# A change to a kernel

A Trainium2 kernel in raw Bass. Each change is traced through the code before it is run; then its result is given, and at the end why.

## The inputs

From the reference program:

~~~python
kernel_name = 'mk_decoder_postln_d2_seqx_r4_7dc2b3'
~~~

The reference program's inputs, by name, type and shape:

~~~text
x: float32 [8, 256, 512]
ctx_1024: float32 [8, 256, 256]
mask_BxS2_bf1: bool [8, 256]
L0_attn_wq: float32 [512, 512]
L0_attn_wk: float32 [512, 512]
L0_attn_wv: float32 [512, 512]
L0_attn_wo: float32 [512, 512]
L0_xattn_Wq: float32 [512, 512]
L0_xattn_bq: float32 [512]
L0_xattn_Wk: float32 [256, 512]
L0_xattn_bk: float32 [512]
L0_xattn_Wv: float32 [256, 512]
L0_xattn_bv: float32 [512]
L0_xattn_Wkv_dca: float32 [256, 1024]
L0_xattn_bkv_dca: float32 [1024]
L0_xattn_qn_w: float32 [32]
L0_xattn_qn_b: float32 [32]
L0_xattn_kn_w: float32 [32]
L0_xattn_kn_b: float32 [32]
L0_xattn_kn_dca_w: float32 [32]
L0_xattn_kn_dca_b: float32 [32]
L0_xattn_Wo: float32 [512, 512]
L0_xattn_bo: float32 [512]
L0_ffn_W_g: float32 [2048, 512]
L0_ffn_W_u: float32 [2048, 512]
L0_ffn_W_d: float32 [512, 2048]
L1_attn_Wq: float32 [512, 2048]
L1_attn_bq: float32 [2048]
L1_attn_Wk: float32 [512, 128]
L1_attn_bk: float32 [128]
L1_attn_Wv: float32 [512, 128]
L1_attn_bv: float32 [128]
L1_attn_Wo: float32 [2048, 512]
L1_attn_bo: float32 [512]
L1_xattn_Wq: float32 [512, 2048]
L1_xattn_Wk: float32 [256, 1024]
L1_xattn_Wv: float32 [256, 1024]
L1_xattn_Wo: float32 [2048, 512]
L1_ffn_w_fc: float32 [2048, 512]
L1_ffn_w_proj: float32 [512, 2048]
~~~

## The kernel

This version passes the check below. Parts that the changes do not touch are left out, as marked.

~~~python
from contextlib import ExitStack
import numpy as np
import concourse.bass as bass
from concourse import mybir
F32 = mybir.dt.float32
F32R = mybir.dt.float32r
BF16 = mybir.dt.bfloat16
I32 = mybir.dt.int32
U8 = mybir.dt.uint8
ALU = mybir.AluOpType
ACT = mybir.ActivationFunctionType
AX = mybir.AxisListType
RED = bass.bass_isa.ReduceOp
P = 128
B, S, D = 8, 256, 512
KD = D // P
QT = S // P
C = 256
KC = C // P
# ... lines 20 to 23 left out
class Batch:
    def __init__(self, c, i=None, pairs=0):
        self.c, self.i, self.pairs = c, i, pairs
    def plus(self, d):
        return Batch(self.c + d, self.i, self.pairs)
    @property
    def parity(self):
        return self.c % 2
    @property
    def turn(self):
        return self.c // B
    @property
    def members(self):
        return [self.c + 2 * k for k in range(self.pairs)] if self.i is not None else [self.c]
    def affine(self, values, waited=True):
        if self.i is None or len(values) == 1:
            return values[0]
        slope = values[-1] - values[-2]
        base = max(v - slope * k for k, v in enumerate(values))
        assert base > 0 or not waited, values
        return base + self.i * slope if slope else base
    def columns(self, scale, shift, size):
        at = (scale * (self.c % B) + shift) * size
        if self.i is None:
            return slice(at, at + size)
# ... lines 49 to 59 stand in the diff
        self.place = {r: {} for r in rings}
        self.before = {r: {} for r in rings}
        self.buffer = {r: {} for r in rings}
        total = {e: 0 for e in events}
        for b, jobs in self.slots:
            local = {r: 0 for r in rings}
            number = {r: sum(job[0] in kinds for job in jobs) for r, (_, kinds) in rings.items()}
            for job in jobs:
                key = (job[0], b + job[1], *job[2:])
                for e, weight in events.items():
                    w = weight.get(job[0], 0)
                    w = w(key[1] // B) if callable(w) else w
# ... lines 72 to 86 left out
    def done(self, event, batch, kind, *args):
        got = [self.count[event].get((kind, m, *args)) for m in batch.members]
        if all(g is None for g in got):
            return None
        assert None not in got, (event, kind, args, got)
        return batch.affine(got)
# ... lines 93 to 98 left out
    def freed(self, ring, event, batch, kind, *args, of=None):
        keys = [self.before[ring][(kind, m, *args)] for m in batch.members]
        if keys[0] is None and batch.i is None:
            return None
        if of is not None:
            keys = [None if k is None else of(k) for k in keys]
        got = [0 if k is None else self.count[event][k] for k in keys]
        value = batch.affine(got)
        return None if isinstance(value, int) and value == 0 else value
    def walk(self, eng, do):
# ... lines 109 to 120 stand in the diff
        for job in self.epilogue:
            do(job, Batch(B * len(self.firsts) - 1 + job[1]))
def nonzero(value):
    return not isinstance(value, int) or value > 0
def passes(hi_lo_a, hi_lo_b):
    (ah, al), (bh, bl) = hi_lo_a, hi_lo_b
    return [(ah, bh), (ah, bl), (al, bh)]
def split_high(eng, out, in_, scale=1.0):
    return eng.activation(out, in_, ACT.Copy, scale=scale)
def split_low(eng, out, in_, high, scale=1.0):
    if scale == 1.0:
        return eng.tensor_tensor(out, in_, high.bitcast(F32), ALU.subtract)
    return eng.scalar_tensor_tensor(out, in_, scale, high.bitcast(F32), ALU.mult, ALU.subtract)
def inverse_root_column(eng, linked, n, half, root, tmp):
    eng.tensor_scalar(root.bitcast(I32), half.bitcast(I32), -0.5, RSQRT_SEED, ALU.mult, ALU.add).then_inc(linked, 1)
    for step in range(3):
        eng.wait_ge(linked, n + 2 * step + 1)
        eng.tensor_scalar(tmp, root, root, half, ALU.mult, ALU.mult).then_inc(linked, 1)
# ... lines 139 to 142 left out
def norm_statistics(eng, linked, n, y, st, eps):
# ... lines 144 to 148 left out
    eng.tensor_scalar(st[:, 8:9], st[:, 7:8], eps, 0.5, ALU.add, ALU.mult).then_inc(linked, 1)
    eng.wait_ge(linked, n + 3)
    return eng.tensor_scalar(st[:, 9:10].bitcast(I32), st[:, 8:9].bitcast(I32), -0.5, POSITIVE_SEED, ALU.mult, ALU.add)
def newton_root(eng, rooting, n, half, root, tmp, three_halves):
    for step in range(3):
        if step:
            eng.wait_ge(rooting, n + 4 * step)
        eng.tensor_tensor(tmp, root, half, ALU.mult).then_inc(rooting, 1)
        eng.wait_ge(rooting, n + 4 * step + 1)
        eng.tensor_tensor(tmp, tmp, root, ALU.mult).then_inc(rooting, 1)
        eng.wait_ge(rooting, n + 4 * step + 2)
        eng.tensor_tensor(tmp, three_halves, tmp, ALU.subtract).then_inc(rooting, 1)
        eng.wait_ge(rooting, n + 4 * step + 3)
        ins = eng.tensor_tensor(root, root, tmp, ALU.mult)
        if step < 2:
            ins.then_inc(rooting, 1)
# ... lines 165 to 168 left out
def norm_apply(eng, y, out, st):
    return eng.tensor_scalar(out, y, st[:, 6:7], st[:, 9:10], ALU.subtract, ALU.mult)
def add_head(eng, out, probs, values):
    for kt, (high, low) in enumerate(probs):
# ... lines 173 to 180 left out
def step_lists(number, lags, batch_jobs, front):
# ... lines 182 to 192 left out
    def slot(prev, nxt):
        return [job for s in range(number) for job in step(s, prev, nxt)]
    tail = [job for s in range(number, max(batch_jobs) + 1) for job in step(s, False, False)]
    prologue = [(k[0], 0, *k[1:]) for s in sorted(front) for k in front[s]]
    return prologue, slot(False, True), slot(True, True), slot(True, False), tail
def prepare_transposed(nc, g, name, w, sources, behind):
    loaded = [g.sem(f"{name}_w{n}_loaded") for n in range(len(sources))]
    turned, high, low = g.sem(name + "_w_turned"), g.sem(name + "_w_high"), g.sem(name + "_w_low")
    tiles = [(n, it) for n in range(len(sources)) for it in range(KD)]
    with nc.sbuf_tensor(name + "_raw", [P, len(sources), KD, D], F32) as raw, nc.Block() as block:
        @block.sync
        def _(eng):
            for n, src in enumerate(sources):
                eng.dma_start(raw[:, n, :, :], src.rearrange("(o p) i -> p o i", p=P)).then_inc(loaded[n], 16)
# ... lines 207 to 209 left out
        def _(eng):
            for k, (n, it) in enumerate(tiles):
                if it == 0:
                    eng.wait_ge(loaded[n], 16)
# ... lines 214 to 218 left out
                ins.then_inc(turned, 1)
        @block.scalar
        def _(eng):
            for k, (n, it) in enumerate(tiles):
                eng.wait_ge(turned, k + 1)
                split_high(eng, w[n][0][:, it, :], g.R[:, k % g.NR, :]).then_inc(high, 1)
# ... lines 225 to 229 left out
def self_attention_0(nc, g, x, wq, wk, wv, wo):
    H, HD = 16, 32
# ... lines 232 to 235 left out
    NS = 4 * NU
# ... lines 237 to 239 left out
    front = {0: [("xload",)], 3: [("xt", 0)], 4: [("xt", 1)], 5: [("q", 0)], 8: [("q", 1)], 9: [("k", 0)], 10: [("k", 1)],
             12: [("v", 0)], 13: [("v", 1)]}
    prologue, first, middle, last, tail = step_lists(NS, lags, tile_jobs, front)
    ring = ("xt", "q", "k", "v", "pt", "at", "out")
    halves = ("xt", "q", "k", "v", "pt", "at")
    plan = Plan(
        prologue, first, middle, last, tail,
        events={"full": dict.fromkeys(ring, 1), "high": dict.fromkeys(halves, 1), "low": dict.fromkeys(ring, 1),
                "score": {"score": 1}, "max": {"max": 1}, "exp": {"exp": 1}, "av": {"av": 1},
                "norm": {"norm": 1}, "copied": {"xload": 1}, "stats": {"out": 1}, "rooting": {"out": POOL_ROOT_STEPS},
                "root": {"out": 1}, "link": {"norm": 3, "out": STATISTICS_STEPS, "fin": 1}},
        rings={"R": (g.NR, ring), "P": (NP, {"exp": lambda u, r: 4 * u + r}), "T": (NT, {"pt": lambda u, r: 4 * u + r}), "S": (3, {"score": score_bank})})
    with ExitStack() as mem:
        def sb(name, shape, dt=F32):
            return mem.enter_context(nc.sbuf_tensor("a0_" + name, shape, dt))
        def pair(name, shape):
            return sb(name + "_hi", shape, F32R), sb(name + "_lo", shape, F32R)
        w_q, w_k, w_v, w_o = w = [pair(n, [P, KD, D]) for n in ("wq", "wk", "wv", "wo")]
# ... lines 258 to 263 left out
        xT = pair("xT", [P, KD, S])
# ... lines 265 to 274 left out
        st = sb("st", [P, 12])
        rden = sb("rden", [P, H])
        full, high, low = g.sem("a0_bank_full"), g.sem("a0_high_split"), g.sem("a0_bank_done")
        scored, maxed, exped = g.sem("a0_scores_ready"), g.sem("a0_max_ready"), g.sem("a0_probs_ready")
        added, normed = g.sem("a0_heads_added"), g.sem("a0_heads_ready")
        copied, linked = g.sem("a0_x_copied"), g.sem("a0_link")
        gathered, rooting, rooted = g.sem("a0_variance_ready"), g.sem("a0_root_steps"), g.sem("a0_root_ready")
        block = mem.enter_context(nc.Block())
        @block.tensor
        def _(eng):
            def do(job, b):
# ... lines 286 to 342 left out
                if kind == "av":
# ... lines 344 to 347 left out
                    if gr == 0 and r == 0:
                        eng.wait_ge(low, plan.done("low", b, "v", 1))
                        prev = plan.done("norm", b, "norm", 0) if qt else plan.done("norm", b.plus(-1), "norm", 1)
# ... lines 351 to 471 left out
def sum_products(eng, out, steps, start=True, stop=True):
# ... lines 473 to 475 left out
def prepare_natural(nc, g, name, loads, centred, splits, prefetched=None, behind=((), ())):
    ready, high, low = [g.sem(f"{name}_w_{n}") for n in ("centred", "high", "low")]
    loaded = prefetched or g.sem(name + "_w_loaded")
# ... lines 479 to 516 left out
def cross_attention_0(nc, g, ctx, a):
    H, HD, NDCA = 16, 32, 16
# ... lines 519 to 525 left out
    NS = 4 * NU
# ... lines 527 to 533 left out
    front = {0: [("load",), ("copy", 0), ("yt",)], 2: [("k", 0)], 3: [("xt", 0), ("copy", 1)], 4: [("kn", 0)], 5: [("k", 1)],
             6: [("kt", 0)], 7: [("kn", 1), ("xt", 1)], 8: [("kt", 1)], 10: [("q", 0)], 11: [("q", 1)], 12: [("qn", 0)],
             13: [("qt", 0), ("qn", 1)], 14: [("v", 0)], 15: [("v", 1)]}
    prologue, first, middle, last, tail = step_lists(NS, lags, batch_jobs, front)
# ... lines 538 to 540 left out
    plan = Plan(
        prologue, first, middle, last, tail,
        events={"full": dict.fromkeys(ring, 1), "high": dict.fromkeys(halves, 1), "low": dict.fromkeys(ring, 1),
                "score": {"score": 1}, "max": {"max": 1}, "exp": {"exp": 1}, "av": {"av": 1},
                "norm": {"norm": 1}, "copied": {"copy": 1}, "loaded": {"load": 16},
                "square": {"q": 1, "k": 1}, "normal": {"qn": 1, "kn": 1}, "affine": {"qt": 1, "kt": 1},
# ... lines 547 to 550 left out
    with ExitStack() as mem:
        def sb(name, shape, dt=F32):
            return mem.enter_context(nc.sbuf_tensor("x0_" + name, shape, dt))
        def pair(name, shape):
            return sb(name + "_hi", shape, F32R), sb(name + "_lo", shape, F32R)
        w_q, w_o = pair("wq", [P, KD, D]), pair("wo", [P, KD, D])
        w_k, w_v, w_dk, w_dv = (pair(n, [P, KC, D]) for n in ("wk", "wv", "wdk", "wdv"))
# ... lines 558 to 564 left out
        yT = pair("yT", [P, KC, S])
        ydT = pair("ydT", [P, KC, P])
        with ExitStack() as raws:
# ... lines 568 to 602 left out
            filled, scaled, stacked = g.sem("x0_constants"), g.sem("x0_norms_scaled"), g.sem("x0_bias_stacked")
# ... lines 604 to 631 left out
        xT = pair("xT", [P, KD, S])
# ... lines 633 to 646 left out
        st = [sb(f"st{t}", [P, 12]) for t in range(QT)]
        rden = sb("rden", [P, H])
        full, high, low = g.sem("x0_bank_full"), g.sem("x0_high_split"), g.sem("x0_bank_done")
        scored, maxed, exped = g.sem("x0_scores_ready"), g.sem("x0_max_ready"), g.sem("x0_probs_ready")
        added, normed = g.sem("x0_heads_added"), g.sem("x0_heads_ready")
        copied, loaded, linked = g.sem("x0_x_copied"), g.sem("x0_ctx_loaded"), g.sem("x0_link")
        squared, affined = g.sem("x0_squares_ready"), g.sem("x0_affine_ready")
        gathered, rooting, rooted = g.sem("x0_variance_ready"), g.sem("x0_root_steps"), g.sem("x0_root_ready")
# ... lines 655 to 673 left out
        def _(eng):
            def do(job, b):
# ... lines 676 to 684 left out
                if kind in ("q", "k"):
                    eng.wait_ge(gathered, plan.done("stats", b, kind, *a))
                    half, root, tmp = (hst[kind + str(a[0])][:, n, :] for n in range(3))
# ... lines 688 to 704 left out
        def _(eng):
            def do(job, b):
# ... lines 707 to 762 left out
                if kind == "av":
# ... lines 764 to 766 left out
                    if gr == 0 and r == 0:
                        eng.wait_ge(low, plan.done("low", b, "v", 1))
                        prev = plan.done("norm", b, "norm", 0) if qt else plan.done("norm", b.plus(-1), "norm", 1)
# ... lines 770 to 807 left out
        def _(eng):
            def do(job, b):
                kind, a = job[0], job[2:]
                if kind in ("qt", "kt"):
# ... lines 812 to 818 left out
                    for lo_c, hi_c, wb, n in cols:
                        ins = eng.activation(dst[:, :, lo_c:hi_c], src[:, :, lo_c:hi_c], ACT.Identity,
                                             scale=wb[:, n:n + 1], bias=wb[:, n + 1:n + 2])
# ... lines 822 to 858 left out
        def _(eng):
            def do(job, b):
# ... lines 861 to 866 left out
                if kind in ("q", "k"):
                    eng.wait_ge(squared, plan.done("square", b, kind, *a))
                    n = plan.start("link", b, 1, kind, *a)
                    half, root = (hst[kind + str(a[0])][:, n, :] for n in range(2))
# ... lines 871 to 932 left out
def prepare_signs(nc, g, w_gate, w_up, w_down, gateT, upT, downT):
    NBUF = 3
    HT = 4 * KD
    chunks = [(w, c) for w in range(3) for c in range(4)]
    loaded = [g.sem(f"f0_w_loaded{i}") for i in range(NBUF)]
    positive, signed = g.sem("f0_w_positive"), g.sem("f0_w_signed")
    turned, copied = g.sem("f0_w_turned"), g.sem("f0_w_copied")
# ... lines 940 to 995 left out
def ternary_ffn_0(nc, g, w_gate, w_up, w_down, prefetch):
    HT = 4 * KD
    LAG = 3
    NP = 4
    def slot(prev, nxt):
        jobs = []
        for m in range(HT):
            jobs.append(("up", 0, m))
            if m:
                jobs.append(("hid", 0, m - 1))
            if m >= LAG:
                jobs.append(("down", 0, m - LAG))
            if prev and m in (1, 2):
                jobs.append(("fin", -1, m - 1))
            if prev and m in (4, 5):
                jobs.append(("apply", -1, m - 4))
            if nxt and m in (6, 7):
                jobs.append(("ln", 1, m - 6))
            if nxt and m in (9, 11):
                jobs.append(("round", 1, (m - 9) // 2))
            if nxt and m in (12, 14):
                jobs.append(("qt", 1, (m - 12) // 2))
        jobs.append(("hid", 0, HT - 1))
        return jobs + [("down", 0, m) for m in range(HT - LAG, HT)]
# ... lines 1020 to 1022 left out
    plan = Plan(
        [("ln", 0, 0), ("ln", 0, 1), ("round", 0, 0), ("round", 0, 1), ("qt", 0, 0), ("qt", 0, 1)],
        slot(False, True), slot(True, True), slot(True, False),
        [("fin", 0, 0), ("fin", 0, 1), ("apply", 0, 0), ("apply", 0, 1)],
        events={"full": dict.fromkeys(ring, 1), "free": dict.fromkeys(frees, 1), "quant": {"round": 1},
                "turned": {"qt": 1}, "z": {"up": 1}, "silu": {"up": 1}, "high": {"hid": 1}, "low": {"hid": 1},
# ... lines 1029 to 1035 left out
    with ExitStack() as mem:
        def sb(name, shape, dt=F32):
            return mem.enter_context(nc.sbuf_tensor("f0_" + name, shape, dt))
# ... lines 1039 to 1054 left out
        st = {n: [sb(f"st_{n}{t}", [P, 12]) for t in range(QT)] for n in ("ln", "fin")}
        full, free, quantised = g.sem("f0_bank_full"), g.sem("f0_bank_free"), g.sem("f0_x_rounded")
        turned, zed, silued = g.sem("f0_x_turned"), g.sem("f0_gate_scaled"), g.sem("f0_gate_ready")
        high, low, downed = g.sem("f0_high_split"), g.sem("f0_low_split"), g.sem("f0_down_added")
        summed, linked, filled = g.sem("f0_sum_ready"), g.sem("f0_link"), g.sem("f0_ones_filled")
        gathered, rooting, rooted = g.sem("f0_variance_ready"), g.sem("f0_root_steps"), g.sem("f0_root_ready")
# ... lines 1061 to 1209 left out
        self.loads, self.loaded = loads, g.sem(name + "_w_loaded")
# ... lines 1211 to 1221 left out
def self_attention_1(nc, g, w, prefetch):
    NHEADS, HD = 16, 128
    SCALE = 1.0 / HD
    def slot(prev, nxt):
        p, n = (lambda *j: [j] if prev else []), (lambda *j: [j] if nxt else [])
        return (n("load", 1) + [("score", 0), ("max", 0)] + n("xt", 1, 0) + p("av", -1) + n("xt", 1, 1) + [("exp", 0)]
                + p("out", -1, 0) + n("kq", 1) + p("out", -1, 1) + [("scale", 0)] + n("v", 1) + p("fin", -1, 0)
                + [("pt", 0)] + p("fin", -1, 1))
    ring = ("xt", "kq", "v", "pt", "av", "out")
    halves = ("xt", "kq", "v", "pt", "av")
    plan = Plan(
        [("load", 0), ("xt", 0, 0), ("xt", 0, 1), ("kq", 0), ("v", 0)], slot(False, True), slot(True, True),
        slot(True, False), [("av", 0), ("out", 0, 0), ("out", 0, 1), ("fin", 0, 0), ("fin", 0, 1)],
        events={"full": dict.fromkeys(ring, 1), "high": dict.fromkeys(halves, 1), "low": dict.fromkeys(ring, 1),
                "score": {"score": 1}, "max": {"max": 1}, "exp": {"exp": 1}, "scaled": {"scale": 1},
                "copied": {"load": 1}, "link": {"max": 1, "scale": 1, "out": STATISTICS_STEPS, "fin": 1},
                "stats": {"out": 1}, "rooting": {"out": POOL_ROOT_STEPS}, "root": {"out": 1}},
        rings={"R": (4, ring)})
    with ExitStack() as mem:
        def sb(name, shape, dt=F32):
            return mem.enter_context(nc.sbuf_tensor("a1_" + name, shape, dt))
        def pair(name, shape):
            return sb(name + "_hi", shape, F32R), sb(name + "_lo", shape, F32R)
        w_k, w_v, w_o = pair("wk", [P, KD, HD]), pair("wv", [P, KD, HD]), pair("wo", [P, D])
# ... lines 1246 to 1264 left out
        xT = pair("xT", [P, KD, S])
# ... lines 1266 to 1272 left out
        st = [sb(f"st{t}", [P, 12]) for t in range(QT)]
        full, high, low = g.sem("a1_bank_full"), g.sem("a1_high_split"), g.sem("a1_bank_done")
        scored, maxed, exped = g.sem("a1_scores_ready"), g.sem("a1_max_ready"), g.sem("a1_exp_ready")
        scaled, copied, linked = g.sem("a1_probs_ready"), g.sem("a1_x_copied"), g.sem("a1_link")
        gathered, rooting, rooted = g.sem("a1_variance_ready"), g.sem("a1_root_steps"), g.sem("a1_root_ready")
# ... lines 1278 to 1291 left out
        def _(eng):
            def do(job, b):
# ... lines 1294 to 1337 left out
                if kind == "out":
                    eng.wait_ge(low, plan.done("low", b, "av"))
# ... lines 1340 to 1355 left out
        def _(eng):
            def do(job, b):
                kind, a = job[0], job[2:]
                if kind == "load":
                    if (count := plan.done("full", b.plus(-2), "xt", 1)) is not None:
                        eng.wait_ge(full, count)
                    eng.activation(xs[b.parity][:, :, :].rearrange("p t d -> p (t d)"),
                                   g.x[:, b.columns(1, 0, QT * D)], ACT.Copy).then_inc(copied, 1)
                if kind in halves:
# ... lines 1365 to 1370 left out
                    ins.then_inc(high, 1)
                if kind == "exp":
                    eng.wait_ge(maxed, plan.done("max", b, "max"))
# ... lines 1374 to 1376 left out
                    ins.then_inc(exped, 1)
            plan.walk(eng, do)
        @block.vector
        def _(eng):
            def do(job, b):
                kind, a = job[0], job[2:]
                if kind in halves:
                    eng.wait_ge(high, plan.done("high", b, kind, *a))
# ... lines 1385 to 1390 left out
                if kind == "max":
                    eng.wait_ge(scored, plan.done("score", b, "score"))
# ... lines 1393 to 1396 left out
                    eng.tensor_scalar(nmax[:, :], nmax[:, :], SCALE, None, ALU.mult).then_inc(maxed, 1)
                if kind == "scale":
                    eng.wait_ge(exped, plan.done("exp", b, "exp"))
# ... lines 1400 to 1405 left out
                    ins.then_inc(scaled, 1)
                if kind == "out":
# ... lines 1408 to 1411 left out
                    eng.tensor_tensor(x_tile, g.R[:, plan.buf("R", b, "out", t), :], x_tile, ALU.add).then_inc(low, 1)
                    eng.wait_ge(low, plan.done("low", b, "out", t))
                    eng.tensor_copy(st[t][:, 11:12], g.three_halves[:, :])
                    norm_statistics(eng, linked, n, x_tile, st[t], 1e-5).then_inc(gathered, 1)
                if kind == "fin":
                    t, = a
                    x_tile = g.x[:, b.columns(QT, t, D)]
                    eng.wait_ge(rooted, plan.done("root", b, "out", t))
                    norm_apply(eng, x_tile, x_tile, st[t]).then_inc(linked, 1)
            plan.walk(eng, do)
class RawProjections(Prefetch):
    def __init__(self, nc, g, mem, wq, wk, wv, wo, heads=4, kv_heads=2):
        super().__init__(g, "x1", [])
        self.sources, self.q_width, self.kv_width = (wq, wk, wv, wo), heads * P, kv_heads * P
        self.q, self.o, self.k, self.v = (mem.enter_context(nc.sbuf_tensor("x1_raw_" + n, shape, F32)) for n, shape in (
            ("q", [P, KD, heads * P]), ("o", [P, heads, D]), ("k", [P, KC, kv_heads * P]), ("v", [P, KC, kv_heads * P])))
        self.loads = self.of_turn(0)
    def of_turn(self, turn):
        wq, wk, wv, wo = self.sources
        qcols = slice(turn * self.q_width, (turn + 1) * self.q_width)
        kcols = slice(turn * self.kv_width, (turn + 1) * self.kv_width)
        tiles = "(k p) n -> p k n"
        return [(self.q[:, :, :], wq[:, qcols].rearrange(tiles, p=P)), (self.k[:, :, :], wk[:, kcols].rearrange(tiles, p=P)),
                (self.v[:, :, :], wv[:, kcols].rearrange(tiles, p=P)), (self.o[:, :, :], wo[qcols, :].rearrange(tiles, p=P))]
def cross_attention_1(nc, g, ctx, mask, raw):
# ... lines 1437 to 1447 stand in the diff
            + p("av", -1, 1) + n("v", 1)
            + [("score", 0, 1, 1), ("max", 0, 0, 1), ("exp", 0, 0, 1)] + p("out", -1, 0) + [("pt", 0, 0)]
# ... lines 1450 to 1466 stand in the diff
                    "whigh": {"qkv": 1, "o": 1}, "wlow": {"qkv": 1, "o": 1}, "qkvloaded": {"qkv": 48}, "oloaded": {"o": 16}},
            rings={"R": (4, ring), "T": (NT, {"pt": lambda h: h})}, turns=NPASS)
    with ExitStack() as mem:
        def sb(name, shape, dt=F32):
# ... lines 1471 to 1477 stand in the diff
        with nc.sbuf_tensor("x1_mask8", [P, B * S], U8) as mask8, nc.Block() as block:
            loaded8, made, cleared = g.sem("x1_mask_loaded"), g.sem("x1_mask_made"), g.sem("x1_row_made")
            @block.sync
            def _(eng):
                eng.dma_start(mask8[:, :], mask.rearrange("b s -> (b s)").partition_broadcast(P)).then_inc(loaded8, 16)
            @block.vector
            def _(eng):
                eng.wait_ge(loaded8, 16)
                eng.tensor_scalar(masked[:, :], mask8[:, :], 1.0, -NEG, ALU.subtract, ALU.mult).then_inc(made, 1)
                eng.tensor_reduce(some[:, :], mask8[:, :].rearrange("p (b s) -> p b s", b=B), AX.X,
                                  ALU.max).then_inc(made, 1)
            @block.gpsimd
            def _(eng):
                eng.memset(first_row[:, :], 0.0).then_inc(cleared, 1)
                eng.wait_ge(cleared, 1)
                eng.memset(first_row[0:1, :], 1.0).then_inc(cleared, 1)
# ... lines 1494 to 1500 stand in the diff
        probs = [[sb(f"probs{t}{r}", [P, 2, S]) for r in range(2)] for t in range(QT)]
        probsT = [pair(f"probsT{i}", [P, QT, S]) for i in range(NT)]
        oT = pair("oT", [P, NH, S])
        nmax = sb("nmax", [P, QT, 2, 2])
# ... lines 1505 to 1512 stand in the diff
        def tensor_job(eng, job, b):
            kind, a = job[0], job[2:]
            if kind in ring:
                bank = g.R[:, plan.buf("R", b, kind, *a), :]
                if (count := plan.freed("R", "low", b, kind, *a)) is not None:
                    eng.wait_ge(low, count)
            if kind == "xt":
                eng.wait_ge(copied, plan.done("copied", b, "load"))
                for kt in range(KD):
                    ins = eng.transpose(bank[:, kt * P:(kt + 1) * P], xs[b.parity][:, a[0], kt * P:(kt + 1) * P], g.ident[:, :])
                ins.then_inc(full, 1)
            if kind == "yt":
                eng.wait_ge(loaded, plan.done("loaded", b, "load"))
                for k in range(KC):
                    for t in range(QT):
                        ins = eng.transpose(bank[:, k * S + t * P:k * S + (t + 1) * P], ys[:, t, k * P:(k + 1) * P],
# ... lines 1529 to 1551 stand in the diff
                t, r = a
                eng.wait_ge(low, plan.done("low", b, "q", r))
                if (count := plan.done("exp", b.plus(-1), "exp", t, r)) is not None:
                    eng.wait_ge(exped, count)
                for j in range(2):
                    out = g.S[:, 2 * t + r, j * S:(j + 1) * S]
                    eng.matmul(out, first_row[:, :], masked[:, b.columns(1, 0, S)], start=True, stop=False)
                    steps = [(qh[:, 2 * r + j, t * P:(t + 1) * P], kh[:, r, :])
                             for qh, kh in passes(qT[b.parity], kT[b.parity])]
                    ins = sum_products(eng, out, steps, start=False)
                ins.then_inc(scored, 1)
            if kind == "pt":
                h, = a
                eng.wait_ge(scaled, plan.done("scaled", b, "scale", QT - 1, h // 2))
# ... lines 1566 to 1570 left out
            if kind == "av":
                r, = a
                eng.wait_ge(low, plan.done("low", b, "pt", 2 * r + 1))
                for j in range(2):
                    pT = probsT[plan.buf("T", b, "pt", 2 * r + j)]
                    steps = [(vh[:, kt, r * HD:(r + 1) * HD], ph[:, kt, :]) for kt in range(QT)
                             for vh, ph in passes(V[b.parity], pT)]
                    ins = sum_products(eng, bank[:, j * S:(j + 1) * S], steps)
                ins.then_inc(full, 1)
            if kind == "out":
                t, = a
                if b.turn:
                    eng.wait_ge(w_low, plan.done("wlow", Batch(B * b.turn), "o"))
                eng.wait_ge(low, plan.done("low", b, "av", 1))
                steps = [(oh[:, h, t * P:(t + 1) * P], wh[:, h, :]) for h in range(NH) for oh, wh in passes(oT, w_o)]
                sum_products(eng, bank, steps).then_inc(full, 1)
        def parts(kind, b, a):
# ... lines 1588 to 1596 stand in the diff
                return half, *(t[:, :, :] for t in (kT if kind == "k" else V)[b.parity])
            if kind == "av":
                return half, *(t[:, 2 * a[0]:2 * a[0] + 2, :] for t in oT)
            return half, *(t[:, :, :] for t in probsT[plan.buf("T", b, "pt", *a)])
        def scalar_job(eng, job, b):
            kind, a = job[0], job[2:]
            if kind in ("qkv", "o"):
                eng.wait_ge(full, plan.done("full", b.plus(-1), *(("q", 1) if kind == "qkv" else ("out", 1))))
                if kind == "qkv":
                    eng.wait_ge(full, plan.done("full", b.plus(-1), "v"))
                    eng.wait_ge(w_qkv_loaded, plan.done("qkvloaded", b, "qkv"))
                else:
                    eng.wait_ge(w_o_loaded, plan.done("oloaded", b, "o"))
                for src, hi, _ in weight_splits(kind):
                    ins = split_high(eng, hi, src)
# ... lines 1612 to 1617 stand in the diff
                t, r = a
                eng.wait_ge(maxed, plan.done("max", b, "max", t, r))
                for j in range(2):
                    ins = eng.activation(probs[t][r][:, j, :], g.S[:, 2 * t + r, j * S:(j + 1) * S], ACT.Exp,
                                         bias=nmax[:, t, r, j:j + 1], accum_out=total[:, t, r, j:j + 1])
                ins.then_inc(exped, 1)
        def vector_job(eng, job, b):
            kind, a = job[0], job[2:]
            if kind in ("qkv", "o"):
# ... lines 1627 to 1630 left out
            if kind in halves:
                src, hi, lo = parts(kind, b, a)
                eng.wait_ge(high, plan.done("high", b, kind, *a))
                split_low(eng, lo, src, hi, SCALE if kind == "q" else 1.0).then_inc(low, 1)
            if kind == "max":
                t, r = a
                eng.wait_ge(scored, plan.done("score", b, "score", t, r))
                eng.tensor_reduce(nmax[:, t, r, :], g.S[:, 2 * t + r, :].rearrange("p (j k) -> p j k", j=2), AX.X,
                                  ALU.max, negate=True).then_inc(maxed, 1)
            if kind == "scale":
                t, r = a
                eng.wait_ge(exped, plan.done("exp", b, "exp", t, r))
                n = plan.start("link", b, 1, "scale", t, r)
                if nonzero(n):
                    eng.wait_ge(linked, n)
                eng.reciprocal(total[:, t, r, :], total[:, t, r, :]).then_inc(linked, 1)
                eng.wait_ge(linked, n + 1)
                eng.tensor_scalar(total[:, t, r, :], total[:, t, r, :], some[:, b.columns(1, 0, 1)], None,
                                  ALU.mult).then_inc(rtotalled, 1)
            if kind == "out":
# ... lines 1651 to 1659 stand in the diff
                        eng.wait_ge(linked, n)
                    eng.tensor_tensor(sums, bank, sums, ALU.add).then_inc(low, 1)
                    eng.wait_ge(low, plan.done("low", b, "out", t))
                    eng.tensor_copy(st[t][:, 11:12], g.three_halves[:, :])
                    norm_statistics(eng, linked, n, sums, st[t], 1e-5).then_inc(gathered, 1)
# ... lines 1665 to 1674 stand in the diff
                                g.x[:, b.columns(1, 0, QT * D)]).then_inc(copied, 1)
            if kind == "out" and b.turn == final:
                t, = a
                eng.wait_ge(gathered, plan.done("stats", b, "out", t))
                norm_root(eng, rooting, plan.start("rooting", b, POOL_ROOT_STEPS, "out", t, waited=False), st[t],
                          g.three_halves[:, :]).then_inc(rooted, 1)
            if kind == "scale":
                t, r = a
                eng.wait_ge(rtotalled, plan.done("rtotal", b, "scale", t, r))
                eng.tensor_tensor(probs[t][r][:, :, :], probs[t][r][:, :, :],
                                  total[:, t, r, :].unsqueeze(2).to_broadcast([P, 2, S]), ALU.mult).then_inc(scaled, 1)
        def sync_job(eng, job, b):
            if job[0] in ("qkv", "o") and b.turn < final:
                eng.wait_ge(w_low, plan.done("wlow", b, job[0]))
# ... lines 1689 to 1699 stand in the diff
        prepare_natural(nc, g, "x1", raw.loads, [], weight_splits("qkv") + weight_splits("o"), prefetched=raw.loaded)
        block = mem.enter_context(nc.Block())
        @block.tensor
        def _(eng):
# ... lines 1704 to 1722 left out
def round_e4m3(eng, linked, n, lifted, value, tmp, out):
    eng.tensor_scalar(lifted.bitcast(I32), lifted.bitcast(I32), EXPONENT, HALF_BIT, ALU.bitwise_and, ALU.bitwise_or).then_inc(linked, 1)
    eng.wait_ge(linked, n + 1)
    eng.scalar_tensor_tensor(tmp, lifted, LEAST, value, ALU.max, ALU.add).then_inc(linked, 1)
    eng.wait_ge(linked, n + 2)
    return eng.scalar_tensor_tensor(out, lifted, LEAST, tmp, ALU.max, ALU.subtract, reverse1=True)
def fp8_ffn_1(nc, g, w_fc, w_proj, out):
    HT = 4 * KD
# ... lines 1731 to 1734 left out
    def slot(prev, nxt):
        jobs = []
        for m in range(HT // 2):
            jobs.append(("up", 0, m))
            if prev and m in (1, 3):
                jobs.append(("fin", -1, m // 2))
            if prev and m in (4, 6):
                jobs.append(("apply", -1, m // 2 - 2))
            if m >= LAG:
                jobs.append(("down", 0, m - LAG))
        return jobs + [("down", 0, m) for m in range(HT // 2 - LAG, HT // 2)]
    plan = Plan(
        [], slot(False, True), slot(True, True), slot(True, False), [("fin", 0, 0), ("fin", 0, 1), ("apply", 0, 0), ("apply", 0, 1)],
        events={"full": {"up": 1}, "relu": {"up": 1}, "square": {"up": 1}, "round": {"up": 1}, "down": {"down": 1},
                "sum": {"fin": 1}, "link": {"up": 2, "fin": STATISTICS_STEPS, "apply": 1},
                "stats": {"fin": 1}, "rooting": {"fin": POOL_ROOT_STEPS}, "root": {"fin": 1}},
        rings={"R": (4, ("up",)), "H": (NP, ("up",)), "Z": (2, ("up",))})
    with ExitStack() as mem:
        def sb(name, shape, dt=F32):
            return mem.enter_context(nc.sbuf_tensor("f1_" + name, shape, dt))
        xT, fcT = sb("xT", [P, KD, B * S], BF16), sb("fcT", [P, KD, HT * P], BF16)
        projT = sb("projT", [P, HT, D], BF16)
        amax = sb("amax", [P, 4])
        scale, inverse = sb("scale", [P, 4]), sb("inverse", [P, 4])
        lifted = sb("lift", [P, 4])
        scaled = sb("scaled", [P, 4])
        chunks = [(w, c) for w in (X, FC, PROJ) for c in range(4)]
        with ExitStack() as raws:
# ... lines 1763 to 1765 left out
            tmp = raws.enter_context(nc.sbuf_tensor("f1_w_tmp", [P, W], F32))
            rounded = [raws.enter_context(nc.sbuf_tensor(f"f1_w_rounded{i}", [P, W], BF16)) for i in range(2)]
            loaded = [g.sem(f"f1_w_loaded{i}") for i in range(2)]
            maxed, reduced, ready = g.sem("f1_amax_ready"), g.sem("f1_amax_reduced"), g.sem("f1_scales_ready")
            lifted_s, rounded_s, linked = g.sem("f1_w_scaled"), g.sem("f1_w_rounded"), g.sem("f1_w_link")
            turned, copied = g.sem("f1_w_turned"), g.sem("f1_w_copied")
            with nc.Block() as block:
# ... lines 1773 to 1775 left out
                def _(eng):
                    eng.dma_start(raw[0][:, :, :].rearrange("p c (j d) -> p (c j) d", j=4),
                                  w_fc.rearrange("(j p) d -> p j d", p=P)).then_inc(loaded[0], 16)
                    eng.dma_start(raw[1][:, :, :], w_proj.rearrange("(c p) h -> p c h", p=P)).then_inc(loaded[1], 16)
                @block.vector
                def _(eng):
                    chain = 0
                    for w in (X, FC, PROJ):
                        if w != X:
                            eng.wait_ge(loaded[w - FC], 16)
                        src = g.x[:, :] if w == X else raw[w - FC][:, :, :].rearrange("p c n -> p (c n)")
                        eng.tensor_reduce(amax[:, w:w + 1], src, AX.X, ALU.max, apply_absolute_value=True).then_inc(maxed, 1)
# ... lines 1788 to 1791 left out
                        eng.reciprocal(inverse[:, w:w + 1], scale[:, w:w + 1]).then_inc(linked, 1)
# ... lines 1793 to 1795 left out
                        for n in [n for n, (v, _) in enumerate(chunks) if v == w]:
                            eng.wait_ge(lifted_s, n + 1)
                            if n >= 2:
                                eng.wait_ge(turned, 2 * (n - 1))
# ... lines 1800 to 1810 left out
                def _(eng):
                    def scale_chunk(n):
# ... lines 1813 to 1817 left out
                        eng.activation(lift[n % 2][:, :], source(w, c), ACT.Copy,
                                       scale=lifted[:, w:w + 1]).then_inc(lifted_s, 1)
# ... lines 1820 to 1908 left out
        st = [sb(f"st{t}", [P, 12]) for t in range(QT)]
        full, relued, squared = g.sem("f1_bank_full"), g.sem("f1_relu_ready"), g.sem("f1_square_ready")
        rounded, downed, summed, linked = g.sem("f1_hidden_ready"), g.sem("f1_down_added"), g.sem("f1_sum_ready"), g.sem("f1_link")
        stored = g.sem("out_stored")
        gathered, rooting, rooted = g.sem("f1_variance_ready"), g.sem("f1_root_steps"), g.sem("f1_root_ready")
# ... lines 1914 to 1939 left out
        def _(eng):
            def do(job, b):
                if job[0] == "up":
# ... lines 1943 to 1945 left out
                    eng.activation(relu[z][:, :], g.R[:, plan.buf("R", b, "up", m), :], ACT.Relu,
                                   scale=scaled[:, 2:3]).then_inc(relued, 1)
# ... lines 1948 to 2008 left out
        self.S = banks[:, 4:8, :]
# ... lines 2010 to 2015 left out
    def sb(self, name, shape, dt=F32):
        return self.mem.enter_context(self.nc.sbuf_tensor(name, shape, dt))
# ... lines 2018 to 2078 left out
~~~

## The check

Each version is built for the chip and then run in the instruction-level simulator with its race detector on. The run must end, and the outputs must be finite and agree with the reference within bounds. A version can fail by a data race, a semaphore race, a deadlock, NaN or inf, wrong values, a read of memory that it has not written, or a refusal by the build. The simulator fills memory that was never written with NaN and refuses most reads of bytes that still belong to an earlier tile.

## Change 1, to the kernel above

~~~diff
--- before.py
+++ after.py
@@ -49,11 +49,11 @@
         return bass.ds(self.i * (2 * scale * size) + at, size)
 class Plan:
     def __init__(self, prologue, first, middle, last, epilogue, events, rings, turns=1):
-        self.firsts, self.lasts = (first, last) if turns > 1 else ([first], [last])
-        self.prologue, self.middle, self.epilogue = prologue, middle, epilogue
+        self.firsts, self.middles, self.lasts = (first, middle, last) if turns > 1 else ([first], [middle], [last])
+        self.prologue, self.epilogue = prologue, epilogue
         self.slots = [(0, prologue)]
         for turn in range(turns):
-            self.slots += [(B * turn, self.firsts[turn])] + [(B * turn + b, middle) for b in range(1, B - 1)]
+            self.slots += [(B * turn, self.firsts[turn])] + [(B * turn + b, self.middles[turn]) for b in range(1, B - 1)]
             self.slots += [(B * turn + B - 1, self.lasts[turn])]
         self.slots += [(B * turns - 1, epilogue)]
         self.count = {e: {} for e in events}
@@ -109,12 +109,12 @@
         for job in self.prologue:
             do(job, Batch(job[1]))
         pairs = (B - 2) // 2
-        for turn, (first, last) in enumerate(zip(self.firsts, self.lasts)):
+        for turn, (first, middle, last) in enumerate(zip(self.firsts, self.middles, self.lasts)):
             for job in first:
                 do(job, Batch(B * turn + job[1]))
             with eng.Fori(0, pairs) as i:
                 for c in (1, 2):
-                    for job in self.middle:
+                    for job in middle:
                         do(job, Batch(B * turn + c, i, pairs).plus(job[1]))
             for job in last:
                 do(job, Batch(B * turn + B - 1 + job[1]))
@@ -1437,11 +1437,11 @@
     NPASS, NH, NKV, HD = 4, 4, 2, 128
     SCALE = float(1.0 / np.float32(np.sqrt(HD)))
     NT = 2
-    def slot(prev, nxt, qkv=False, o=False):
-        p, n = (lambda *j: [j] if prev else []), (lambda *j: [j] if nxt else [])
+    def slot(prev, nxt, fresh, qkv=False, o=False):
+        p, n, f = (lambda *j: [j] if prev else []), (lambda *j: [j] if nxt else []), (lambda *j: [j] if fresh else [])
         return (
-            n("load", 1) + [("score", 0, 0, 0)] + ([("qkv", 1)] if qkv else []) + p("max", -1, 1, 1) + n("yt", 1) + p("exp", -1, 1, 1) + p("av", -1, 0)
-            + n("k", 1) + p("scale", -1, 1, 1) + n("xt", 1, 0) + n("xt", 1, 1)
+            n("load", 1) + [("score", 0, 0, 0)] + ([("qkv", 1)] if qkv else []) + p("max", -1, 1, 1) + f("yt", 1) + p("exp", -1, 1, 1) + p("av", -1, 0)
+            + n("k", 1) + p("scale", -1, 1, 1) + f("xt", 1, 0) + f("xt", 1, 1) + f("park", 1)
             + [("score", 0, 1, 0), ("max", 0, 0, 0), ("exp", 0, 0, 0)] + n("q", 1, 0) + [("scale", 0, 0, 0)]
             + p("pt", -1, 2) + p("pt", -1, 3)
             + [("score", 0, 0, 1), ("max", 0, 1, 0), ("exp", 0, 1, 0)] + n("q", 1, 1) + [("scale", 0, 1, 0)]
@@ -1450,17 +1450,19 @@
             + [("scale", 0, 0, 1)] + p("out", -1, 1) + [("pt", 0, 1)] + p("fin", -1, 0) + p("fin", -1, 1) + ([("o", 0)] if o else []))
     ring = ("xt", "yt", "q", "k", "v", "pt", "av", "out")
     halves = ("xt", "yt", "q", "k", "v", "pt", "av")
-    front = [("load", 0), ("xt", 0, 0), ("xt", 0, 1), ("yt", 0), ("k", 0), ("q", 0, 0), ("v", 0), ("q", 0, 1)]
+    front = [("load", 0), ("yt", 0), ("xt", 0, 0), ("xt", 0, 1), ("park", 0), ("k", 0), ("q", 0, 0), ("v", 0), ("q", 0, 1)]
     tail = [("max", 0, 1, 1), ("exp", 0, 1, 1), ("av", 0, 0), ("scale", 0, 1, 1), ("pt", 0, 2), ("pt", 0, 3), ("av", 0, 1),
             ("out", 0, 0), ("out", 0, 1), ("fin", 0, 0), ("fin", 0, 1)]
     final = NPASS - 1
-    firsts = [slot(turn > 0, True, o=turn > 0) for turn in range(NPASS)]
-    lasts = [slot(True, turn < final, qkv=turn < final) for turn in range(NPASS)]
+    firsts = [slot(turn > 0, True, turn == 0, o=turn > 0) for turn in range(NPASS)]
+    middles = [slot(True, True, turn == 0) for turn in range(NPASS)]
+    lasts = [slot(True, turn < final, False, qkv=turn < final) for turn in range(NPASS)]
     plan = Plan(
-            front, firsts, slot(True, True), lasts, tail,
+            front, firsts, middles, lasts, tail,
             events={"full": dict.fromkeys(ring, 1), "high": dict.fromkeys(halves, 1), "low": dict.fromkeys(ring, 1),
                     "score": {"score": 1}, "max": {"max": 1}, "exp": {"exp": 1}, "rtotal": {"scale": 1},
-                    "scaled": {"scale": 1}, "copied": {"load": 1}, "loaded": {"load": 16},
+                    "scaled": {"scale": 1}, "copied": {"load": lambda turn: turn == 0},
+                    "loaded": {"load": 16}, "parked": {"park": 16},
                     "link": {"scale": 1, "out": lambda turn: STATISTICS_STEPS * (turn == final), "fin": lambda turn: turn == final},
                     "stats": {"out": lambda turn: turn == final}, "root": {"out": lambda turn: turn == final},
                     "rooting": {"out": lambda turn: POOL_ROOT_STEPS * (turn == final)},
@@ -1471,7 +1473,7 @@
             return mem.enter_context(nc.sbuf_tensor("x1_" + name, shape, dt))
         def pair(name, shape):
             return sb(name + "_hi", shape, F32R), sb(name + "_lo", shape, F32R)
-        acc = sb("acc", [P, B * QT * D])
+        parked = nc.dram_tensor("x1_parked", [B, P, 2, (KD + KC) * S], F32, kind="Internal").ap()
         masked = sb("masked", [P, B * S], BF16)
         some = sb("some", [P, B])
         first_row = sb("first_row", [P, P], BF16)
@@ -1494,7 +1496,9 @@
         w_q, w_o = pair("wq", [P, KD, NH * HD]), pair("wo", [P, NH, D])
         w_k, w_v = pair("wk", [P, KC, NKV * HD]), pair("wv", [P, KC, NKV * HD])
         xs, ys = [sb(f"xs{i}", [P, QT, D]) for i in range(2)], sb("ys", [P, QT, C])
-        xT, yT = pair("xT", [P, KD, S]), pair("yT", [P, KC, S])
+        turned = [sb(f"turned{i}", [P, 2, (KD + KC) * S], F32R) for i in range(2)]
+        xT = [tuple(t[:, n, 0:KD * S].rearrange("p (k n) -> p k n", k=KD) for n in range(2)) for t in turned]
+        yT = [tuple(t[:, n, KD * S:(KD + KC) * S].rearrange("p (k n) -> p k n", k=KC) for n in range(2)) for t in turned]
         qT = [pair(f"qT{i}", [P, NH, S]) for i in range(2)]
         kT = [pair(f"kT{i}", [P, NKV, S]) for i in range(2)]
         V = [pair(f"V{i}", [P, QT, NKV * HD]) for i in range(2)]
@@ -1505,8 +1509,8 @@
         total = sb("total", [P, QT, 2, 2])
         st = [sb(f"st{t}", [P, 12]) for t in range(QT)]
         names = ("bank_full", "high_split", "bank_done", "scores_ready", "max_ready", "exp_ready", "rtotal_ready",
-                 "probs_ready", "x_copied", "ctx_loaded", "link", "variance_ready", "root_steps", "root_ready")
-        full, high, low, scored, maxed, exped, rtotalled, scaled, copied, loaded, linked, gathered, rooting, rooted = (
+                 "probs_ready", "x_copied", "ctx_loaded", "parked", "link", "variance_ready", "root_steps", "root_ready")
+        full, high, low, scored, maxed, exped, rtotalled, scaled, copied, loaded, parked_s, linked, gathered, rooting, rooted = (
             g.sem("x1_" + n) for n in names)
         w_qkv_loaded, w_o_loaded = g.sem("x1_next_qkv_loaded"), g.sem("x1_next_o_loaded")
         w_high, w_low = g.sem("x1_next_high_split"), g.sem("x1_next_low_split")
@@ -1529,23 +1533,31 @@
                                             g.ident[:, :])
                 ins.then_inc(full, 1)
             if kind == "q":
-                eng.wait_ge(low, plan.done("low", b, "xt", 1))
+                if b.turn == 0:
+                    eng.wait_ge(low, plan.done("low", b, "xt", 1))
+                else:
+                    eng.wait_ge(loaded, plan.done("loaded", b, "load"))
                 for j in range(2):
                     h = 2 * a[0] + j
-                    steps = [(wh[:, kt, h * HD:(h + 1) * HD], xh[:, kt, :]) for kt in range(KD) for wh, xh in passes(w_q, xT)]
+                    steps = [(wh[:, kt, h * HD:(h + 1) * HD], xh[:, kt, :])
+                             for kt in range(KD) for wh, xh in passes(w_q, xT[b.parity])]
                     ins = sum_products(eng, bank[:, j * S:(j + 1) * S], steps)
                 ins.then_inc(full, 1)
             if kind == "k":
                 if b.turn:
                     eng.wait_ge(w_low, plan.done("wlow", Batch(B * b.turn), "qkv"))
-                eng.wait_ge(low, plan.done("low", b, "yt"))
+                if b.turn == 0:
+                    eng.wait_ge(low, plan.done("low", b, "yt"))
+                else:
+                    eng.wait_ge(loaded, plan.done("loaded", b, "load"))
                 for n in range(NKV):
-                    steps = [(wh[:, k, n * HD:(n + 1) * HD], yh[:, k, :]) for k in range(KC) for wh, yh in passes(w_k, yT)]
+                    steps = [(wh[:, k, n * HD:(n + 1) * HD], yh[:, k, :])
+                             for k in range(KC) for wh, yh in passes(w_k, yT[b.parity])]
                     ins = sum_products(eng, bank[:, n * S:(n + 1) * S], steps)
                 ins.then_inc(full, 1)
             if kind == "v":
                 for t in range(QT):
-                    steps = [(yh[:, k, t * P:(t + 1) * P], wh[:, k, :]) for k in range(KC) for yh, wh in passes(yT, w_v)]
+                    steps = [(yh[:, k, t * P:(t + 1) * P], wh[:, k, :]) for k in range(KC) for yh, wh in passes(yT[b.parity], w_v)]
                     ins = sum_products(eng, bank[:, t * NKV * HD:(t + 1) * NKV * HD], steps)
                 ins.then_inc(full, 1)
             if kind == "score":
@@ -1588,9 +1600,9 @@
             bank = g.R[:, plan.buf("R", b, kind, *a), :]
             half = bank.rearrange("p (m n) -> p m n", m=2)
             if kind == "xt":
-                return bank.rearrange("p (m n) -> p m n", m=KD), *(t[:, :, a[0] * P:(a[0] + 1) * P] for t in xT)
+                return bank.rearrange("p (m n) -> p m n", m=KD), *(t[:, :, a[0] * P:(a[0] + 1) * P] for t in xT[b.parity])
             if kind == "yt":
-                return half, *(t[:, :, :] for t in yT)
+                return half, *(t[:, :, :] for t in yT[b.parity])
             if kind == "q":
                 return half, *(t[:, 2 * a[0]:2 * a[0] + 2, :] for t in qT[b.parity])
             if kind in ("k", "v"):
@@ -1612,6 +1624,9 @@
                 ins.then_inc(w_high, 1)
             if kind in halves:
                 src, hi, _ = parts(kind, b, a)
+                if kind == "yt" or (kind == "xt" and a[0] == 0):
+                    if (count := plan.done("parked", b.plus(-2), "park")) is not None:
+                        eng.wait_ge(parked_s, count)
                 eng.wait_ge(full, plan.done("full", b, kind, *a))
                 split_high(eng, hi, src, SCALE if kind == "q" else 1.0).then_inc(high, 1)
             if kind == "exp":
@@ -1651,9 +1666,9 @@
                 t, = a
                 eng.wait_ge(full, plan.done("full", b, "out", t))
                 bank = g.R[:, plan.buf("R", b, "out", t), :]
-                sums = acc[:, b.columns(QT, t, D)]
+                sums = g.x[:, b.columns(QT, t, D)]
                 if b.turn < final:
-                    eng.tensor_tensor(sums, bank, g.x[:, b.columns(QT, t, D)] if b.turn == 0 else sums, ALU.add).then_inc(low, 1)
+                    eng.tensor_tensor(sums, bank, sums, ALU.add).then_inc(low, 1)
                 else:
                     n = plan.start("link", b, STATISTICS_STEPS, "out", t)
                     if nonzero(n):
@@ -1665,10 +1680,10 @@
             if kind == "fin" and b.turn == final:
                 t, = a
                 eng.wait_ge(rooted, plan.done("root", b, "out", t))
-                norm_apply(eng, acc[:, b.columns(QT, t, D)], g.x[:, b.columns(QT, t, D)], st[t]).then_inc(linked, 1)
+                norm_apply(eng, g.x[:, b.columns(QT, t, D)], g.x[:, b.columns(QT, t, D)], st[t]).then_inc(linked, 1)
         def pool_job(eng, job, b):
             kind, a = job[0], job[2:]
-            if kind == "load":
+            if kind == "load" and b.turn == 0:
                 if (count := plan.done("full", b.plus(-2), "xt", 1)) is not None:
                     eng.wait_ge(full, count)
                 eng.tensor_copy(xs[b.parity][:, :, :].rearrange("p t d -> p (t d)"),
@@ -1689,11 +1704,21 @@
                 for n, (place, source) in enumerate(raw.of_turn(b.turn + 1)):
                     if (n == 3) == (job[0] == "o"):
                         eng.dma_start(place, source).then_inc(w_o_loaded if n == 3 else w_qkv_loaded, 16)
-            if job[0] == "load":
+            if job[0] == "load" and b.turn == 0:
                 if (count := plan.done("full", b.plus(-1), "yt")) is not None:
                     eng.wait_ge(full, count)
                 src = ctx.rearrange("b (t p) c -> p b t c", p=P)[:, b.columns(1, 0, 1)]
                 eng.dma_start(ys[:, :, :], src.rearrange("p b t c -> p (b t) c")).then_inc(loaded, 16)
+            if job[0] == "park":
+                eng.wait_ge(low, plan.done("low", b, "xt", 1))
+                eng.dma_start(parked_row(b), turned[b.parity].bitcast(F32).rearrange("p n c -> p (n c)")).then_inc(parked_s, 16)
+            if job[0] == "load" and b.turn:
+                if b.turn == 1 and b.i is None and b.c == B:
+                    eng.wait_ge(parked_s, 16 * B)
+                eng.wait_ge(full, plan.done("full", b.plus(-1), "k"))
+                eng.dma_start(turned[b.parity].bitcast(F32).rearrange("p n c -> p (n c)"), parked_row(b)).then_inc(loaded, 16)
+        def parked_row(b):
+            return parked[b.columns(1, 0, 1)].rearrange("b p n c -> p (b n c)")
         def weight_splits(kind):
             pairs = [(raw.q, w_q), (raw.k, w_k), (raw.v, w_v)] if kind == "qkv" else [(raw.o, w_o)]
             return [(r[:, :, :], w[0][:, :, :], w[1][:, :, :]) for r, w in pairs]
~~~

### Trace

1. The hunks in order.
 - `Plan` takes a list `middles`, one per turn, and `walk` zips it.
 - `slot` gains `fresh`, which gates `yt`, `xt` and the new job `park`. `front` puts `yt` before `xt` and adds `park`. `middles` is `fresh` only in turn 0, and `lasts` never is.
 - Events: `copied` counts only in turn 0, and `parked` gives 16 per `park`.
 - SBUF `acc` goes. DRAM `parked` [8,128,2,1536] comes.
 - `xT`/`yT` become views of `turned[0..1]`, each [P,2,1536] F32R.
 - Semaphore `parked_s` is added.
 - Tensor `q`/`k`/`v` read `xT[b.parity]`/`yT[b.parity]`, and `q` and `k` wait on `loaded` in turns 1 to 3.
 - Scalar splits of `yt` and `xt 0` wait on `parked_s` for batch b-2.
 - Vector sums and norm go in place in `g.x`.
 - Pool `load` runs in turn 0 only.
 - Sync gains the `park` store and the reload.

2. Space. `acc` was 8·2·512·4 = 32 KiB per partition. The old `xT`/`yT` took 8 + 4 = 12 KiB. `turned` takes 2·2·1536·4 = 24 KiB. The net change is 20 KiB less, so nothing grows.

3. Plan counts. Turn 0 slots hold `yt(b+1)`, `xt(b+1)` and `park(b+1)` in the first slot and the middle slots, so with `front` the parks cover batches 0 to 7. The last slot of turn 0 (batch 7) has `load` for batch 8 and no fresh jobs. `parked` counts are therefore 16, 32, ..., 128. In the middle loop at c=1, b=2 has members 2, 4, 6; `b.plus(-2)` gives 0, 2, 4 with values 16, 48, 80, so `affine` gives 16 + 32i. At c=2 it gives 32 + 32i. For batches 0 and 1, `done` finds no key and returns None, so no wait. The ring placement lines after line 72 are left out, so the effect of shorter slots on `R` cannot be checked here.

4. In-place sums. Does `sums = g.x[...]` overwrite x before Pool copies it? The Pool copy of batch b increments `copied`, `xt(b)` waits for it, `q`, `score` and finally `out(b)` follow by waits, and the vector add waits `full` of `out`. It is ordered. Later turns read `g.x` only as the running sum. `norm_apply` is elementwise on one slice and waits on `rooted`, so in-place is sound.

5. Reload hazards, turn 1 on. `load(8)` writes `turned[0]`, last used by batch 6. Its readers are k, q and v of batch 6, and `eng.wait_ge(full, plan.done("full", b.plus(-1), "k"))` waits for k(7), issued after v(6) on the tensor queue. The Trainium skill's TensorE page says matmuls complete in program order, so these reads are over. The park of batch 6 may still be reading, but `eng.wait_ge(parked_s, 16 * B)` needs all 128, the sum of every park, so no mixture can meet it early. It also orders every later row read after its DRAM write, since sync issues in order. The condition `b.turn == 1 and b.i is None and b.c == B` is true exactly for Batch(8) from the last slot of turn 0.

6. The `loaded` semaphore. Can two loads be in flight on it? `load(9)` waits for k(8), which waited `loaded` for batch 8. `load(8)` waits for k(7), which waited `low` of `yt(7)`, whose transpose waited `loaded` for batch 7. Only one is ever in flight. `v` has no wait of its own, but follows `k` on the same queue with that wait met.

7. Deadlock in turn 1? Sync: `load(9)` in slot 8 needs k(8), a tensor job of slot 7, which needs `load(8)` issued in slot 7 and the weights of `qkv`, issued after `load(8)` on sync. The weight job waits for splits that depend on q and v of batch 7, in slot 6. No cycle shows.

8. The park store. `park(b)` waits `low` of `xt(b,1)`. `yt(b)` and `xt(b,0)` precede it on Vector, so both halves of `turned` are written when the wait is met. The source is viewed as F32 and the DRAM row is [P,3072] F32, the same dtype, so no cast on the HWDGE queue. The partition dimension is dim 0 on the SBUF side, and `b` has size 1.

9. Scalar overwrites. `yt(2)` writes `turned[0]`, which `park(0)` reads. The tensor readers of batch 0 precede the `yt(2)` transposes on the tensor queue, so `full` covers them. For the DMA, the guard is `eng.wait_ge(parked_s, count)` with count 16.
 Can anything but `park(0)` supply those 16? `park(1)` increments the same `parked_s`. It is a job of slot 0, while `yt(2)` is in slot 1.

10. What holds `park(1)` back until `park(0)` has landed? Sync runs `park(0)`, `load(1)`, `park(1)`. `load(1)` waits `full` of `yt(0)`, which says nothing of the park. `park(1)` waits `low` of `xt(1,1)`; that chain goes back through scalar's splits of batch 1, whose park wait was for batch -1 and was therefore not emitted. So no wait stands between `park(0)` completing and `park(1)` issuing.
 The same holds for every later pair: before `park(b-1)` the chain contains a wait for `park(b-3)` only. At `yt(4)`, the middle trip with i=1, the wait is 48, while `park(2)` and `park(3)` can both be in flight.

11. Does the queue order help? The Trainium skill's DMA page states that completion is not FIFO per issuing engine, and that when two DMAs in flight share a semaphore a wait for the earlier one's count can be met partly by the later one's engine increments. It asks for one semaphore per in-flight slot. Here 16 can be made of, say, 12 increments from `park(0)` and 4 from `park(1)`. Scalar then writes `turned[0]` while `park(0)` still reads it. The passing code elsewhere keeps separate semaphores such as `loaded[n]`, or a single DMA in flight as in step 6, or waits for a full total.

12. Weighing. The wait on `parked_s` at `yt(2)` can be met by different increments, independent of timing in the ordering sense, and no other printed line orders the two stores. A data race between `park(0)` reading and scalar writing `turned[0]` follows from it, but the ambiguous wait comes first. By time alone the first store would normally be long finished, so values would probably be right. A detector that trusted the order of one queue would let the version pass. The forecast is a semaphore race on `parked_s`.

Verdict before the run: it fails with a semaphore race (chance of passing: 27 in 100).

### Result

The version passed the check. It also gave the right result on a Trainium2 chip.

## Why change 1 passed

A near version failed with a data race:

~~~text
RaceCondition: Single-core race (core 0)
WRITE(x1_turned1) without proper synchronization with prior op READ(x1_turned1) that updates x1_parked to 32, but this WRITE only waited on x1_parked >= 16. The prior op is SDMA packets on HWDGE queue of SP (qSPDynamicHW) engines 0,1,2,3,4,5,6,7,8,9,10,11,12,13,14,15 (#91 on engine 0).
Prior Instruction I-22049 :  SP DMACopy wait:S[x1_bank_done]>=8 out=[dt.float32@x1_parked_set+393216:[[3072, 128], [1, 3072]]] in=[dt.float32@x1_turned1_set:[[3072, 128], [1, 3072]]] queue=qSPDynamicHW mode=Copy oob_is_err=True cce_op=AluOpType.bypass single_packet=False ant_dge_precooked=True  update:S[x1_parked]+=16
[cut]
~~~

From that version to this one:

~~~diff
--- before.py
+++ after.py
@@ -1451,5 +1451,5 @@
     ring = ("xt", "yt", "q", "k", "v", "pt", "av", "out")
     halves = ("xt", "yt", "q", "k", "v", "pt", "av")
-    front = [("load", 0), ("xt", 0, 0), ("xt", 0, 1), ("yt", 0), ("park", 0), ("k", 0), ("q", 0, 0), ("v", 0), ("q", 0, 1)]
+    front = [("load", 0), ("yt", 0), ("xt", 0, 0), ("xt", 0, 1), ("park", 0), ("k", 0), ("q", 0, 0), ("v", 0), ("q", 0, 1)]
     tail = [("max", 0, 1, 1), ("exp", 0, 1, 1), ("av", 0, 0), ("scale", 0, 1, 1), ("pt", 0, 2), ("pt", 0, 3), ("av", 0, 1),
             ("out", 0, 0), ("out", 0, 1), ("fin", 0, 0), ("fin", 0, 1)]
@@ -1711,10 +1711,10 @@
                 eng.dma_start(ys[:, :, :], src.rearrange("p b t c -> p (b t) c")).then_inc(loaded, 16)
             if job[0] == "park":
-                eng.wait_ge(low, plan.done("low", b, "yt"))
+                eng.wait_ge(low, plan.done("low", b, "xt", 1))
                 eng.dma_start(parked_row(b), turned[b.parity].bitcast(F32).rearrange("p n c -> p (n c)")).then_inc(parked_s, 16)
             if job[0] == "load" and b.turn:
                 if b.turn == 1 and b.i is None and b.c == B:
                     eng.wait_ge(parked_s, 16 * B)
-                eng.wait_ge(full, plan.done("full", b.plus(-2), "q", 1))
+                eng.wait_ge(full, plan.done("full", b.plus(-1), "k"))
                 eng.dma_start(turned[b.parity].bitcast(F32).rearrange("p n c -> p (n c)"), parked_row(b)).then_inc(loaded, 16)
         def parked_row(b):
~~~

The easiest place to break is the moment `park` starts. Every fresh slot, all of them in turn 0, runs `f("yt", 1)`, then `f("xt", 1, 0) + f("xt", 1, 1) + f("park", 1)`, so `xt 1` is the last split to write `turned[b.parity]`. The line `eng.wait_ge(low, plan.done("low", b, "xt", 1))` therefore covers both halves, and the new `front` puts `yt` first for batch 0 as well.

The near version waited for `yt`. Its front gives seven `low` counts and `yt(1)` the eighth, matching `S[x1_bank_done]>=8`; offset 393216 = 128·3072 is batch 1. That store could read `x1_turned1` before the batch-1 `xt` splits wrote it. The message does not name the writer, but the splits of batch 3 wait for `parked_s` at 32 and the reloads for 128, which leaves the batch-1 `xt` splits. Its `x1_parked >= 16` fits an order inherited through `load(1)`, queued behind `park(0)`.

That inheritance also closes the shared `parked_s`. Sync issues `park(0)`, `load(1)`, `park(1)`, and `park(1)` waits on work behind `yt(1)`, whose transposes wait `loaded`. The Trainium skill's DMA page says a semaphore increment lands only after every earlier write of that SDMA engine, across queues. Both copies have 128 partitions outermost, hence all 16 engines. So `park(0)` has landed before `park(1)` issues.

The trace in hindsight. Step 10 went wrong at "So no wait stands between `park(0)` completing and `park(1)` issuing." Its remark that `load(1)` waits `full` of `yt(0)` is true, but it examined what `load(1)` waits for, not what its completion proves. `load(1)` follows `park(0)` on the SP queue over the same 16 engines, and the transposes of `yt(1)` run `eng.wait_ge(loaded, plan.done("loaded", b, "load"))`. The printed job order and the strongly ordered increment would have shown that `park(1)` cannot overlap `park(0)`.

The claim that `park(2)` and `park(3)` can both be in flight falls the same way, with `load(3)` between them. So does step 11's mixture of 12 and 4: the page's warning concerns two DMAs in flight, and these are not. Step 12 named a semaphore race and a resulting data race; the passing version has neither. Its claim that no other printed line orders the two stores overlooks the wait on `loaded`. Step 8 did state the decisive order of `yt` and `xt`, and step 5 closed the reload soundly, including the reads by `v`. Step 7 misplaced one weight load: at `qkv` of batch 8 sync waits `w_low` and then fetches `raw.of_turn(b.turn + 1)`, which is turn 2, so the weights that `k(8)` needs were not fetched by that job; its finding of no cycle still agrees with the run.

To carry over. When two stores on one HWDGE queue share a semaphore, check whether a DMA issued between them on the same 16 engines is fully waited for before the second store issues. When a store reads a buffer filled by several splits, its wait must cover every one of them, for instance by naming the split that is last in every job list.
